# A change to a kernel

A Trainium2 kernel in Tile for eight cores. Each change is traced through the code before it is run; then its result is given, and at the end why.

## The inputs

From the reference program:

~~~python
kernel_name = 'mk_conv_seq_d4_conv_nchw256_d85dd5'
~~~

The reference program's inputs, by name, type and shape, before any split over the cores:

~~~text
x: bfloat16 [1, 256, 64, 64]
L0_conv_Wf: bfloat16 [256, 256]
L0_conv_Wg: bfloat16 [256, 256]
L0_conv_Wh: bfloat16 [256, 256]
L0_conv_Wv: bfloat16 [256, 256]
L0_conv_Wm: bfloat16 [256, 256]
L1_conv_wq: bfloat16 [32, 256]
L1_conv_bq: bfloat16 [32]
L1_conv_wk: bfloat16 [32, 256]
L1_conv_bk: bfloat16 [32]
L1_conv_wv: bfloat16 [256, 256]
L1_conv_bv: bfloat16 [256]
L1_conv_gamma: bfloat16 [1]
L2_conv_Wq: bfloat16 [256, 256]
L2_conv_bq: bfloat16 [256]
L2_conv_Wk: bfloat16 [256, 256]
L2_conv_bk: bfloat16 [256]
L2_conv_Wv: bfloat16 [256, 256]
L2_conv_bv: bfloat16 [256]
L2_conv_Wo: bfloat16 [256, 256]
L2_conv_bo: bfloat16 [256]
L3_conv_g_w: bfloat16 [128, 256]
L3_conv_g_b: bfloat16 [128]
L3_conv_theta_w: bfloat16 [128, 256]
L3_conv_theta_b: bfloat16 [128]
L3_conv_phi_w: bfloat16 [128, 256]
L3_conv_phi_b: bfloat16 [128]
L3_conv_W_w: bfloat16 [256, 128]
L3_conv_W_b: bfloat16 [256]
~~~

## The kernel

This version passes the check below.

~~~python
import concourse.bass as bass
from concourse import mybir
from concourse.kernels.custom_comms.mesh import tile_mesh_allgather_device, tile_mesh_alltoall_device
from concourse.masks import make_identity
AF = mybir.ActivationFunctionType
ALU = mybir.AluOpType
BF = mybir.dt.bfloat16
F32 = mybir.dt.float32
RG = [list(range(8))]
BANK = 2048
KEYS = [0, 1, 2, 3]
def input_shard_spec():
    return {}
class Acc:
    def __init__(self, total, make):
        self.tile = None
        self.total = total
        self.done = 0
        self.make = make
        self.group = None
def when_done(accs, fn):
    g = [len(accs), fn]
    for a in accs:
        a.group = g
def mix(a, b):
    t = [((i + 0.5) / len(a), 0, x) for i, x in enumerate(a)] + [((i + 0.5) / len(b), 1, x) for i, x in enumerate(b)]
    return [x for _, _, x in sorted(t, key=lambda y: y[:2])]
class Kern:
    def __init__(self, tc, ins, outs):
        self.tc, self.nc, self.ins, self.out = tc, tc.nc, ins, outs[0]
        self.queue = []
        self.pending = []
        self.par = 0
        self.posts = []
        self.fill = []
        self.sbanks = ((0, 3), (3, 3))
        self.n = 0
        self.kv = {}
    def name(self, s):
        self.n += 1
        return f"{s}{self.n}"
    def ps(self, bank, shape, dt=F32, nm="m"):
        return self.psum.tile(shape, dt, name=self.name(nm), offset=bank * BANK)
    def sb(self, shape, dt, nm):
        return self.const.tile(shape, dt, name=nm)
    def tmp(self, shape, dt, tag, bufs=2):
        return self.work.tile(shape, dt, name=self.name(tag), tag=tag, bufs=bufs)
    def unit(self, banks):
        nc = self.nc
        S = self.ps(self.sbanks[self.par][0], [128, len(banks) * 512], nm="S")
        self.par ^= 1
        runs = []
        for b, bank in enumerate(banks):
            i = 0
            while i < len(bank):
                j = i + 1
                while j < len(bank) and bank[j]["id"] == bank[i]["id"] and bank[j]["qc"] == bank[j - 1]["qc"] + 128:
                    j += 1
                runs.append((i, b, (j - i) * 128, bank[i]))
                i = j
        for i, b, n, pc in sorted(runs, key=lambda r: (r[0], r[1])):
            o = b * 512 + i * 128
            nc.tensor.matmul(S[:, o : o + n], pc["k"], pc["q"](pc["qc"], n), start=True, stop=True)
        used = sum(len(b) for b in banks) * 128
        P = self.tmp([128, 1536], BF, "P", 4)
        bias = banks[0][0].get("bias")
        if bias is None:
            nc.scalar.activation(P[:, :used], S[:, :used], AF.Exp)
        else:
            nc.scalar.activation(P[:, :used], S[:, :used], AF.Exp, bias=bias)
        self.pending.append([
            (P[:, b * 512 + i * 128 : b * 512 + i * 128 + 128], pc["pv"]) for b, bank in enumerate(banks) for i, pc in enumerate(bank)
        ])
        if len(self.pending) > 2:
            self.pv()
        if self.posts:
            self.posts[0][0] -= 1
            if self.posts[0][0] <= 0:
                self.posts.pop(0)[1]()
        elif self.fill:
            self.fill.pop(0)()
    def pv(self):
        for lhsT, (acc, (lo, hi), rhs) in self.pending.pop(0):
            if acc.tile is None:
                acc.tile = acc.make()
            acc.done += 1
            self.nc.tensor.matmul(acc.tile[:, lo:hi], lhsT, rhs, start=acc.done == 1, stop=acc.done == acc.total)
            if acc.done == acc.total and acc.group:
                acc.group[0] -= 1
                if acc.group[0] == 0:
                    acc.group[1]()
    def emit(self):
        n = self.sbanks[self.par][1]
        k = 1
        while k < min(n, len(self.queue)) and self.queue[k][0].get("bias") is self.queue[0][0].get("bias"):
            k += 1
        u, self.queue = self.queue[:k], self.queue[k:]
        self.unit(u)
    def attend(self, banks):
        self.queue += banks
        while len(self.queue) >= self.sbanks[self.par][1]:
            self.emit()
    def finish(self, accs):
        while any(a.done < a.total for a in accs):
            if self.queue:
                self.emit()
            else:
                self.pv()
    def step(self):
        if self.posts:
            self.posts.pop(0)[1]()
        elif self.queue:
            self.emit()
        else:
            self.pv()
    def need(self, layer, keys):
        for p in keys:
            while (layer, p) not in self.kv:
                self.step()
    def evac_T(self, srcs, dst, bank, rows=128, eng=None):
        nc = self.nc
        pt = self.ps(bank, [128, len(srcs), rows], BF, "pt")
        for i, s in enumerate(srcs):
            nc.tensor.transpose(pt[:, i, :], s, self.ident[:rows, :rows])
        if eng is nc.scalar:
            nc.scalar.copy(dst, pt[:])
        else:
            nc.vector.tensor_copy(dst, pt[:])
    def load_w(self, key, nm, eng=None):
        o, c = self.ins[key].shape
        P = min(o, 128)
        t = self.sb([P, max(1, o // 128), c], BF, nm + "_n")
        (eng or self.nc.sync).dma_start(t[:], self.ins[key][:, :].rearrange("(k p) c -> p k c", p=P))
        return t
    def wT(self, nat, nm, bank, eng=None):
        P, ko, c = nat.shape
        t = self.sb([128, c // 128, ko * P], BF, nm + "T")
        srcs = [nat[:, k, kc * 128 : (kc + 1) * 128] for kc in range(c // 128) for k in range(ko)]
        self.evac_T(srcs, t[:].rearrange("p a (k o) -> p (a k) o", k=ko), bank, P, eng)
        return t
    def col(self, key, nm, rep=1):
        nc = self.nc
        n = self.ins[key].shape[0]
        p = min(n, 128)
        raw = self.sb([p * rep, max(1, n // 128)], BF, nm + "_r")
        for r in range(rep):
            nc.sync.dma_start(raw[r * p : (r + 1) * p, :], self.ins[key][:].rearrange("(k p) -> p k", p=p))
        f = self.sb([p * rep, max(1, n // 128)], F32, nm)
        nc.vector.tensor_copy(f[:], raw[:])
        return f, raw
    def run(self):
        tc = self.tc
        with tc.sbuf_pool(name="const", bufs=1) as self.const, tc.sbuf_pool(name="work", bufs=2) as self.work, tc.psum_pool(
            name="ps", bufs=1
        ) as self.psum:
            with tc.manual_schedule(engines={mybir.EngineType.PE, mybir.EngineType.Activation}):
                self.body()
    def body(self):
        nc, ins = self.nc, self.ins
        sb = self.sb
        Wf = self.load_w("L0_conv_Wf", "Wf", nc.scalar)
        Wg = self.load_w("L0_conv_Wg", "Wg", nc.scalar)
        pid = nc.sync.partition_id()
        xf = ins["x"][0].rearrange("c h w -> c (h w)")
        xs = sb([128, 2, 16, 32], BF, "xs")
        for kc in range(2):
            v = xf[kc * 128 : (kc + 1) * 128, :].rearrange("c (nb n) -> c nb n", n=256)
            nc.sync.dma_start(xs[:, kc], v[:, :, bass.ds(pid * 32, 32)])
        Wh = self.load_w("L0_conv_Wh", "Wh")
        xo = sb([128, 2, 4, 128], BF, "xo")
        for kc in range(2):
            v = xf[kc * 128 : (kc + 1) * 128, :].rearrange("c (p m) -> c p m", p=4)
            nc.sync.dma_start(xo[:, kc], v[:, :, bass.ds(pid * 128, 128)])
        xo = xo[:].rearrange("c k p m -> c k (p m)")
        warm = sb([128, 512], BF, "warm")
        nc.vector.memset(warm[:].bitcast(F32), 0.0)
        self.ident = sb([128, 128], BF, "ident")
        make_identity(nc, self.ident[:])
        KZ = sb([128, 16, 256], BF, "KZ")
        QT = sb([128, 4, 8, 8, 16], BF, "QT")
        kzf = KZ[:].rearrange("p a b -> p (a b)").bitcast(F32)
        qzf = QT[:].rearrange("d p r o n -> d (p r o n)").bitcast(F32)
        nc.vector.memset(kzf[:, 0:512], 0.0)
        nc.vector.memset(qzf[:, 0:512], 0.0)
        nc.vector.memset(kzf[:, 512:2048], 0.0)
        nc.gpsimd.memset(qzf[:, 512:2048], 0.0)
        V0 = sb([128, 2, 16, 33], BF, "V0")
        nc.gpsimd.memset(V0[:, :, :, 32:33], 1.0)
        s0 = 32.0 ** -0.5
        def spin(n):
            pw = self.ps(5, [128, 512])
            for i in range(n):
                nc.tensor.matmul(pw[:], warm[:, 0:128], warm[:], start=True, stop=True)
        spin(4)
        WfT = self.wT(Wf, "Wf", 0, nc.scalar)
        WgT = self.wT(Wg, "Wg", 1)
        spin(5)
        def qproj(p, hf, bank, split=False):
            pq = self.ps(bank, [32, 16, 32])
            for nb in range(16):
                for kc in range(2):
                    o = p * 64 + hf * 32
                    nc.tensor.matmul(pq[:, nb], xs[:, kc, nb], WfT[:, kc, o : o + 32], start=kc == 0, stop=kc == 1)
            dst = QT[0:32, p, hf * 4 : hf * 4 + 4].rearrange("d r o n -> d (r o) n")
            src = pq[:].rearrange("d n x -> d x n")
            if split:
                nc.scalar.activation(dst[:, 0:16], src[:, 0:16], AF.Copy, scale=s0)
                nc.vector.tensor_scalar(dst[:, 16:32], src[:, 16:32], s0, None, ALU.mult)
            else:
                nc.vector.tensor_scalar(dst, src, s0, None, ALU.mult)
        def kproj(i, bank, split=False):
            pk = self.ps(bank, [32, 2, 256])
            for j in range(2):
                for kc in range(2):
                    nc.tensor.matmul(pk[:, j], xs[:, kc, 2 * i + j], WgT[:, kc, :], start=kc == 0, stop=kc == 1)
            dst = KZ[0:32, 2 * i : 2 * i + 2, :]
            if split:
                nc.scalar.copy(dst[:, 0], pk[:, 0])
                nc.vector.tensor_copy(dst[:, 1], pk[:, 1])
            else:
                nc.vector.tensor_copy(dst, pk[:])
        W = {}
        def vprep():
            W["h"] = self.wT(Wh, "Wh", 6)
        def vproj(oc, bank):
            pv = self.ps(bank, [128, 16, 32])
            for kc in range(2):
                nc.tensor.matmul(
                    pv[:].rearrange("o a b -> o (a b)"),
                    W["h"][:, kc, oc * 128 : (oc + 1) * 128],
                    xs[:, kc].rearrange("c a b -> c (a b)"),
                    start=kc == 0, stop=kc == 1,
                )
            nc.vector.tensor_copy(V0[:, oc, :, 0:32], pv[:])
        qproj(0, 0, 6, True)
        kproj(0, 7, True)
        vprep()
        def pre1():
            kproj(1, 7)
            vproj(0, 6)
        def pre2():
            kproj(2, 7)
            vproj(1, 6)
        stats = sb([128, 56], F32, "stats")
        wnat = {}
        for key, nm in (
            ("L0_conv_Wv", "Wv0"), ("L0_conv_Wm", "Wm0"), ("L1_conv_wq", "wq1"), ("L1_conv_wk", "wk1"), ("L1_conv_wv", "wv1"),
        ):
            wnat[nm] = self.load_w(key, nm)
        W["bk1"], _ = self.col("L1_conv_bk", "bk1", 4)
        bv1, _ = self.col("L1_conv_bv", "bv1")
        gr = sb([128, 1], BF, "gam_r")
        nc.sync.dma_start(gr[:], ins["L1_conv_gamma"][:].unsqueeze(0).broadcast_to([128, 1]))
        for key, nm in (
            ("L2_conv_Wq", "q2"), ("L2_conv_Wk", "k2"), ("L2_conv_Wv", "v2"), ("L2_conv_Wo", "o2"),
            ("L3_conv_theta_w", "t3"), ("L3_conv_phi_w", "p3"), ("L3_conv_g_w", "g3"), ("L3_conv_W_w", "w3"),
        ):
            wnat[nm] = self.load_w(key, nm)
        def prep_out0a():
            W["v0"] = self.wT(wnat["Wv0"], "Wv0", 7)
        def prep_out0b():
            t = sb([128, 2, 256], BF, "WvmT")
            pw = self.ps(7, [128, 2, 256])
            for hd in range(2):
                for m in range(2):
                    nc.tensor.matmul(pw[:, hd], wnat["Wm0"][:, m, hd * 128 : (hd + 1) * 128], W["v0"][:, m, :], start=m == 0, stop=m == 1)
            nc.vector.tensor_copy(t[:], pw[:])
            W["vm"] = t
        def rep4(nm, out):
            def f():
                t = self.wT(wnat[nm], nm, 7)
                r = sb([128, 2, 4, 32], BF, nm + "r")
                for i in range(4):
                    nc.vector.tensor_copy(r[:, :, i, :], t[:])
                W[out] = r
            return f
        def prep1b():
            gm = sb([128, 1], F32, "gam")
            nc.vector.tensor_copy(gm[:], gr[:])
            gbv = sb([128, 2], F32, "gbv")
            nc.vector.tensor_scalar(gbv[:], bv1[:], gm[:, 0:1], None, ALU.mult)
            W["gam"], W["gbv"] = gm, gbv
        def prepw(nm, out=None):
            def f():
                W[out or nm] = self.wT(wnat[nm], nm, 7)
            return f
        def bias_through(nm, wT, b, braw, n):
            pb = self.ps(7, [128, 2])
            for ch in range(2):
                for kc in range(n):
                    nc.tensor.matmul(pb[:, ch : ch + 1], wT[:, kc, ch * 128 : (ch + 1) * 128], braw[:, kc : kc + 1], start=kc == 0, stop=kc == n - 1)
            t = sb([128, 2], F32, nm)
            nc.vector.tensor_tensor(t[:], pb[:], b[:], ALU.add)
            return t
        def prep2():
            W["bq2"], _ = self.col("L2_conv_bq", "bq2")
            _, bvr = self.col("L2_conv_bv", "bv2")
            bo, _ = self.col("L2_conv_bo", "bo2")
            W["bo2"] = bias_through("bo2p", W["o2"], bo, bvr, 2)
        def prep3():
            W["bt3"], _ = self.col("L3_conv_theta_b", "bt3")
            _, bgr = self.col("L3_conv_g_b", "bg3")
            bw, _ = self.col("L3_conv_W_b", "bw3")
            W["bo3"] = bias_through("bo3p", W["w3"], bw, bgr, 1)
        self.fill = [pre1, pre2] + [lambda i=i: kproj(i, 7) for i in range(3, 8)] + [
            lambda: qproj(0, 1, 7),
            prep_out0a, prep_out0b, prep1b, rep4("wq1", "q1"), rep4("wk1", "k1"), prepw("wv1", "v1"),
            lambda: qproj(1, 0, 7), lambda: qproj(1, 1, 7),
            prepw("q2"), prepw("k2"), prepw("v2"),
            lambda: qproj(2, 0, 7), lambda: qproj(2, 1, 7),
            prepw("o2"), prep2, prepw("t3"), prepw("p3"), prepw("g3"), prepw("w3"), prep3,
            lambda: qproj(3, 0, 7), lambda: qproj(3, 1, 7),
        ]
        fills = {1: 16, 2: 21, 3: 30}
        nfill = len(self.fill)
        X = {i: sb([128, 2, 512], F32, f"X{i}") for i in (1, 2, 3)}
        XB = {i: sb([128, 2, 512], BF, f"XB{i}") for i in (1, 2, 3)}
        q1 = sb([128, 512], BF, "q1t")
        q2 = sb([128, 2, 512], BF, "q2t")
        q3 = sb([128, 512], BF, "q3t")
        kv = self.kv
        sh3 = sb([128, 1], F32, "sh3")
        nc.gpsimd.memset(sh3[:], -24.0)
        def gather(key, blocks, src, w):
            n = len(blocks)
            dst = sb([128, 8, n, w], BF, self.name("kv"))
            tile_mesh_allgather_device(
                self.tc, dst[:].rearrange("p r n w -> p r (n w)"), src[:].rearrange("p n w -> p (n w)"),
                "R p f -> S p R f", replica_groups=RG,
            )
            for i, p in enumerate(blocks):
                kv[key, p] = dst[:, :, i, :]
        def rng(blocks):
            return slice(blocks[0] * 128, blocks[-1] * 128 + 128)
        def proj1(p):
            xb, sl = XB[1], rng([p])
            src = sb([128, 1, 386], BF, f"kvs1_{p}")
            nc.gpsimd.memset(src[:, :, 384:386], 1.0)
            pp = self.ps(7, [128, 384])
            for kc in range(2):
                nc.tensor.matmul(pp[:, 0:128], W["q1"][:, kc].rearrange("c a b -> c (a b)"), xb[:, kc, sl], start=kc == 0, stop=kc == 1)
            for kc in range(2):
                nc.tensor.matmul(pp[:, 128:384], xb[:, kc, sl], W["v1"][:, kc, :], start=kc == 0, stop=kc == 1)
            nc.vector.tensor_copy(src[:, 0, 0:384], pp[:])
            gather(1, [p], src, 386)
        def projq1(p):
            sl = rng([p])
            pp = self.ps(7, [128, 128])
            for kc in range(2):
                nc.tensor.matmul(pp[:], W["k1"][:, kc].rearrange("c a b -> c (a b)"), XB[1][:, kc, sl], start=kc == 0, stop=kc == 1)
            nc.vector.tensor_scalar(q1[:, sl], pp[:], W["bk1"][:, 0:1], None, ALU.add)
            for ch in range(2):
                nc.vector.tensor_scalar(X[1][:, ch, sl], X[1][:, ch, sl], W["gbv"][:, ch : ch + 1], None, ALU.add)
        def proj2(p):
            sl, xb = rng([p]), XB[2]
            src = sb([128, 516], BF, self.name("kvs2_"))
            vv = src[:, 256:516].rearrange("p (h e) -> p h e", e=65)
            nc.gpsimd.memset(vv[:, :, 64:65], 1.0)
            pp = self.ps(7, [128, 512])
            for hp in range(2):
                for kc in range(2):
                    nc.tensor.matmul(pp[:, hp * 128 : hp * 128 + 128], W["k2"][:, kc, hp * 128 : hp * 128 + 128], xb[:, kc, sl], start=kc == 0, stop=kc == 1)
            for kc in range(2):
                nc.tensor.matmul(pp[:, 256:512], xb[:, kc, sl], W["v2"][:, kc, :], start=kc == 0, stop=kc == 1)
            nc.vector.tensor_copy(src[:, 0:256], pp[:, 0:256])
            nc.vector.tensor_copy(vv[:, :, 0:64], pp[:, 256:512].rearrange("p (h e) -> p h e", e=64))
            dst = sb([128, 8, 516], BF, f"kv2_{p}")
            tile_mesh_allgather_device(self.tc, dst[:], src[:], "R p f -> S p R f", replica_groups=RG)
            kv[2, p] = dst
        def projq2(blocks):
            nb, sl, xb = len(blocks), rng(blocks), XB[2]
            pp = self.ps(7, [128, 2, nb * 128])
            for ch in range(2):
                for kc in range(2):
                    nc.tensor.matmul(pp[:, ch], W["q2"][:, kc, ch * 128 : ch * 128 + 128], xb[:, kc, sl], start=kc == 0, stop=kc == 1)
            for ch in range(2):
                nc.vector.tensor_scalar(q2[:, ch, sl], pp[:, ch], W["bq2"][:, ch : ch + 1], 0.125, ALU.add, ALU.mult)
            for ch in range(2):
                nc.vector.tensor_scalar(X[2][:, ch, sl], X[2][:, ch, sl], W["bo2"][:, ch : ch + 1], None, ALU.add)
        def proj3(blocks):
            nb, sl, xb = len(blocks), rng(blocks), XB[3]
            src = sb([128, nb, 258], BF, self.name("kvs3_"))
            nc.gpsimd.memset(src[:, :, 256:258], 1.0)
            pp = self.ps(7, [128, 2, nb, 128])
            for kc in range(2):
                nc.tensor.matmul(pp[:, 0].rearrange("p n t -> p (n t)"), W["p3"][:, kc, :], xb[:, kc, sl], start=kc == 0, stop=kc == 1)
            for i, p in enumerate(blocks):
                for kc in range(2):
                    nc.tensor.matmul(pp[:, 1, i], xb[:, kc, rng([p])], W["g3"][:, kc, :], start=kc == 0, stop=kc == 1)
            nc.vector.tensor_copy(src[:, :, 0:256].rearrange("p n (a t) -> p a n t", a=2), pp[:])
            gather(3, blocks, src, 258)
        def projq3(blocks):
            nb, sl, xb = len(blocks), rng(blocks), XB[3]
            pp = self.ps(7, [128, nb * 128])
            for kc in range(2):
                nc.tensor.matmul(pp[:], W["t3"][:, kc, :], xb[:, kc, sl], start=kc == 0, stop=kc == 1)
            nc.vector.tensor_scalar(q3[:, sl], pp[:], W["bt3"][:, 0:1], None, ALU.add)
            for ch in range(2):
                nc.vector.tensor_scalar(X[3][:, ch, sl], X[3][:, ch, sl], W["bo3"][:, ch : ch + 1], None, ALU.add)
        def l0_banks(p, abank):
            acc = Acc(256, lambda: self.ps(abank, [128, 8 * 33], nm="acc"))
            banks = []
            for half in range(2):
                for nb in range(16):
                    for oc in range(2):
                        bank = []
                        for b in range(4):
                            r = half * 4 + b
                            bank.append(dict(
                                id=(nb, oc), k=KZ[:, nb, oc * 128 : oc * 128 + 128],
                                q=lambda c, n: QT[:, p].rearrange("d r o n -> d (r o n)")[:, c : c + n], qc=r * 128,
                                pv=(acc, (r * 33, r * 33 + 33), V0[:, oc, nb, :]),
                            ))
                        banks.append(bank)
            return acc, banks
        def l0_post(p, acc):
            sl = rng([p])
            zo = sb([128, 8, 32], BF, f"zo{p}")
            zT = sb([128, 2, 128], BF, f"zT{p}")
            def s0():
                av = acc.tile[:].rearrange("q (r e) -> q r e", e=33)
                st = stats[:, p * 8 : p * 8 + 8]
                nc.vector.tensor_copy(st, av[:, :, 32])
                rc = self.tmp([128, 8], F32, "rc")
                nc.vector.reciprocal(rc[:], st)
                z = sb([128, 8, 32], BF, f"z{p}")
                nc.vector.tensor_tensor(z[:], av[:, :, 0:32], rc[:].unsqueeze(2).broadcast_to([128, 8, 32]), ALU.mult)
                tile_mesh_alltoall_device(self.tc, zo[:], z[:], replica_groups=RG)
            def s1():
                zf = zo[:].rearrange("q r e -> q (r e)")
                self.evac_T([zf[:, 0:128], zf[:, 128:256]], zT[:], 7)
            def s2():
                pp = self.ps(7, [128, 2, 128])
                for ch in range(2):
                    for kc in range(2):
                        nc.tensor.matmul(pp[:, ch], W["vm"][:, kc, ch * 128 : ch * 128 + 128], zT[:, kc, :], start=kc == 0, stop=kc == 1)
                nc.vector.tensor_tensor(XB[1][:, :, sl], pp[:], xo[:, :, sl], ALU.add)
                nc.vector.tensor_tensor(X[1][:, :, sl], pp[:], xo[:, :, sl], ALU.add)
            s0()
            self.posts += [[3, s1], [1, s2], [1, lambda: proj1(p)], [1, lambda: projq1(p)]]
        def l1_acc(bank):
            return Acc(32, lambda: self.ps(bank, [128, 257], nm="acc"))
        def l1_banks(accs, keys):
            self.need(1, keys)
            pieces = [(p, r, qb) for p in keys for r in range(8) for qb in accs]
            banks = []
            for i in range(0, len(pieces), 4):
                j = len(banks) % 4
                bank = []
                for p, r, qb in pieces[i : i + 4]:
                    t = kv[1, p][:, r]
                    bank.append(dict(
                        id=(p, r), k=t[32 * j : 32 * j + 32, 0:128],
                        q=lambda c, n, j=j: q1[32 * j : 32 * j + 32, c : c + n], qc=qb * 128,
                        pv=(accs[qb], (0, 257), t[:, 128:385]),
                    ))
                banks.append(bank)
            return banks
        def l1_post(qb, acc):
            sl = rng([qb])
            on = sb([128, 256], BF, self.name("on1"))
            def s0():
                t = acc.tile
                st = stats[:, 32 + qb : 33 + qb]
                rc = self.tmp([128, 8], F32, "rc")
                nc.vector.tensor_copy(st, t[:, 256:257])
                nc.vector.reciprocal(rc[:, 0:1], st)
                nc.vector.tensor_scalar(on[:], t[:, 0:256], rc[:, 0:1], None, ALU.mult)
            def s1():
                pt = self.ps(7, [128, 2, 128], BF, "pt")
                for ch in range(2):
                    nc.tensor.transpose(pt[:, ch], on[:, ch * 128 : ch * 128 + 128], self.ident[:])
                nc.vector.scalar_tensor_tensor(XB[2][:, :, sl], pt[:], W["gam"][:, 0:1], X[1][:, :, sl], ALU.mult, ALU.add)
                nc.vector.scalar_tensor_tensor(X[2][:, :, sl], pt[:], W["gam"][:, 0:1], X[1][:, :, sl], ALU.mult, ALU.add)
            s0()
            self.posts += [[1, s1], [1, lambda: proj2(qb)], [1, lambda: projq2([qb])]]
        def l2_acc(bank):
            return Acc(128, lambda: self.ps(bank, [128, 260], nm="acc"))
        def l2_banks(acc, qb, keys):
            self.need(2, keys)
            banks = []
            for p in keys:
                for hp in range(2):
                    for g in range(2):
                        for hh in range(2):
                            bank = []
                            for r in range(g * 4, g * 4 + 4):
                                t = kv[2, p][:, r]
                                h = hp * 2 + hh
                                bank.append(dict(
                                    id=(hh, p, r), k=t[64 * hh : 64 * hh + 64, hp * 128 : hp * 128 + 128],
                                    q=lambda c, n, hh=hh, hp=hp: q2[64 * hh : 64 * hh + 64, hp, c : c + n], qc=qb * 128,
                                    pv=(acc, (h * 65, h * 65 + 65), t[:, 256 + h * 65 : 321 + h * 65]),
                                ))
                            banks.append(bank)
            return banks
        def l2_post(acc, qb):
            sl = rng([qb])
            on = sb([128, 4, 64], BF, f"on2_{qb}")
            oT = sb([128, 2, 128], BF, f"oT{qb}")
            def s0():
                av = acc.tile[:].rearrange("q (h e) -> q h e", e=65)
                st = stats[:, 36 + qb * 4 : 40 + qb * 4]
                nc.vector.tensor_copy(st, av[:, :, 64])
                rc = self.tmp([128, 8], F32, "rc")
                nc.vector.reciprocal(rc[:, 0:4], st)
                nc.vector.tensor_tensor(on[:], av[:, :, 0:64], rc[:, 0:4].unsqueeze(2).broadcast_to([128, 4, 64]), ALU.mult)
            def s1():
                of = on[:].rearrange("q h e -> q (h e)")
                self.evac_T([of[:, 0:128], of[:, 128:256]], oT[:], 7)
            def s2():
                pp = self.ps(7, [128, 2, 128])
                for ch in range(2):
                    for kc in range(2):
                        nc.tensor.matmul(pp[:, ch], W["o2"][:, kc, ch * 128 : ch * 128 + 128], oT[:, kc, :], start=kc == 0, stop=kc == 1)
                nc.vector.tensor_tensor(XB[3][:, :, sl], pp[:], X[2][:, :, sl], ALU.add)
                nc.vector.tensor_tensor(X[3][:, :, sl], pp[:], X[2][:, :, sl], ALU.add)
            s0()
            self.posts += [[1, s1], [1, s2], [1, lambda: proj3([qb])], [1, lambda: projq3([qb])]]
        def l3_acc(bank, nb):
            return Acc(nb * 32, lambda: self.ps(bank, [128, nb * 129], nm="acc"))
        def l3_banks(acc, blocks, keys):
            self.need(3, keys)
            pieces = []
            for p in keys:
                for r in range(8):
                    t = kv[3, p][:, r]
                    for i, qb in enumerate(blocks):
                        pieces.append(dict(
                            id=(p, r), k=t[:, 0:128], q=lambda c, m: q3[:, c : c + m], qc=qb * 128,
                            bias=sh3[:, 0:1], pv=(acc, (i * 129, i * 129 + 129), t[:, 128:257]),
                        ))
            return [pieces[i : i + 4] for i in range(0, len(pieces), 4)]
        def l3_post(acc, blocks):
            nb, sl = len(blocks), rng(blocks)
            n = nb * 128
            on = sb([128, nb, 128], BF, self.name("on3"))
            yT = sb([128, nb, 128], BF, self.name("yT"))
            def s0():
                av = acc.tile[:].rearrange("q (i e) -> q i e", e=129)
                st = stats[:, 52 + blocks[0] : 52 + blocks[0] + nb]
                nc.vector.tensor_copy(st, av[:, :, 128])
                rc = self.tmp([128, 8], F32, "rc")
                nc.vector.reciprocal(rc[:, 0:nb], st)
                nc.vector.tensor_tensor(on[:], av[:, :, 0:128], rc[:, 0:nb].unsqueeze(2).broadcast_to([128, nb, 128]), ALU.mult)
            def s1():
                self.evac_T([on[:, i] for i in range(nb)], yT[:], 7)
            def s2():
                pp = self.ps(7, [128, 2, n])
                for ch in range(2):
                    nc.tensor.matmul(pp[:, ch], W["w3"][:, 0, ch * 128 : ch * 128 + 128], yT[:].rearrange("p i t -> p (i t)"), start=True, stop=True)
                of = self.out[0].rearrange("c h w -> c (h w)")
                for ch in range(2):
                    for i, p in enumerate(blocks):
                        xc = sb([128, 128], BF, self.name("xc"))
                        nc.vector.tensor_tensor(xc[:], pp[:, ch, i * 128 : i * 128 + 128], X[3][:, ch, rng([p])], ALU.add)
                        xg = sb([128, 8, 128], BF, self.name("xg"))
                        tile_mesh_allgather_device(self.tc, xg[:], xc[:], "R p f -> S p R f", replica_groups=RG)
                        nc.sync.dma_start(of[ch * 128 : ch * 128 + 128, p * 1024 : p * 1024 + 1024], xg[:].rearrange("p r f -> p (r f)"))
            s0()
            self.posts += [[1, s1], [1, s2]]
        L0 = {}
        for p in range(3):
            acc, banks = l0_banks(p, 6)
            when_done([acc], lambda p=p, acc=acc: l0_post(p, acc))
            self.attend(banks)
            while nfill - len(self.fill) < fills[p + 1]:
                self.fill.pop(0)()
        while self.queue:
            self.emit()
        self.sbanks = ((0, 2), (2, 2))
        acc, banks = l0_banks(3, 4)
        when_done([acc], lambda acc=acc: l0_post(3, acc))
        a = {0: l1_acc(5), 1: l1_acc(6), 2: l1_acc(4), 3: l1_acc(5)}
        for qb in range(4):
            when_done([a[qb]], lambda qb=qb: l1_post(qb, a[qb]))
        pick = lambda *q: {i: a[i] for i in q}
        self.attend(banks[:16])
        b01 = l1_banks(pick(0, 1), [0, 1])
        self.attend(mix(banks[16:], b01[:4]))
        self.finish([acc])
        self.attend(b01[4:])
        self.attend(l1_banks(pick(0, 1), [2]))
        self.attend(l1_banks(pick(2), [0, 1, 2]))
        for qb in range(3):
            self.attend(l1_banks(pick(qb), [3]))
        self.attend(l1_banks(pick(3), KEYS))
        c = {0: l2_acc(6), 1: l2_acc(5), 2: l2_acc(6), 3: l2_acc(5)}
        for qb in range(4):
            when_done([c[qb]], lambda qb=qb: l2_post(c[qb], qb))
        self.finish([a[3]])
        while self.queue:
            self.emit()
        self.sbanks = ((0, 3), (3, 2))
        self.par = 0
        for keys in ([0], [1], [2]):
            self.attend(l2_banks(c[0], 0, keys))
        self.attend(l2_banks(c[1], 1, [0, 1, 2]))
        self.attend(l2_banks(c[0], 0, [3]))
        self.attend(l2_banks(c[1], 1, [3]))
        self.attend(l2_banks(c[2], 2, KEYS))
        c01, c2, c3 = l3_acc(6, 2), l3_acc(5, 1), l3_acc(6, 1)
        for acc, bl in ((c01, [0, 1]), (c2, [2]), (c3, [3])):
            when_done([acc], lambda acc=acc, bl=bl: l3_post(acc, bl))
        last = l2_banks(c[3], 3, KEYS)
        self.attend(last[:8])
        self.attend(mix(last[8:], l3_banks(c01, [0, 1], [0, 1])))
        self.finish([c[3]])
        self.attend(l3_banks(c01, [0, 1], [2]))
        self.attend(l3_banks(c2, [2], [0, 1, 2]))
        self.attend(l3_banks(c01, [0, 1], [3]))
        self.attend(l3_banks(c2, [2], [3]))
        self.attend(l3_banks(c3, [3], KEYS))
        self.finish([c3])
        while self.posts:
            self.step()
def kernel(tc, ins, outs):
    Kern(tc, ins, outs).run()
~~~

## The check

Each version is built for the chip and then run in the instruction-level simulator with its race detector on. The run must end, and the outputs must be finite and agree with the reference within bounds. A version can fail by a data race, a semaphore race, a deadlock, NaN or inf, wrong values, a read of memory that it has not written, or a refusal by the build. The simulator fills memory that was never written with NaN and refuses most reads of bytes that still belong to an earlier tile. Tile gives a tile its slot at its first write; tiles of one tag take their slots in the order in which the code first writes them, while other ready work may be reordered; a deadlock over slots is found when the kernel is built.

## Change 1, to the kernel above

~~~diff
--- before.py
+++ after.py
@@ -36,6 +36,8 @@
         self.sbanks = ((0, 3), (3, 3))
         self.n = 0
         self.kv = {}
+        self.lag = 3
+        self.misc = 7
     def name(self, s):
         self.n += 1
         return f"{s}{self.n}"
@@ -62,7 +64,7 @@
             o = b * 512 + i * 128
             nc.tensor.matmul(S[:, o : o + n], pc["k"], pc["q"](pc["qc"], n), start=True, stop=True)
         used = sum(len(b) for b in banks) * 128
-        P = self.tmp([128, 1536], BF, "P", 4)
+        P = self.tmp([128, 1536], BF, "P", 5)
         bias = banks[0][0].get("bias")
         if bias is None:
             nc.scalar.activation(P[:, :used], S[:, :used], AF.Exp)
@@ -71,7 +73,7 @@
         self.pending.append([
             (P[:, b * 512 + i * 128 : b * 512 + i * 128 + 128], pc["pv"]) for b, bank in enumerate(banks) for i, pc in enumerate(bank)
         ])
-        if len(self.pending) > 2:
+        if len(self.pending) > self.lag:
             self.pv()
         if self.posts:
             self.posts[0][0] -= 1
@@ -145,15 +147,17 @@
         raw = self.sb([p * rep, max(1, n // 128)], BF, nm + "_r")
         for r in range(rep):
             nc.sync.dma_start(raw[r * p : (r + 1) * p, :], self.ins[key][:].rearrange("(k p) -> p k", p=p))
-        f = self.sb([p * rep, max(1, n // 128)], F32, nm)
-        nc.vector.tensor_copy(f[:], raw[:])
-        return f, raw
+        def f32():
+            f = self.sb([p * rep, max(1, n // 128)], F32, nm)
+            nc.vector.tensor_copy(f[:], raw[:])
+            return f
+        return raw, f32
     def run(self):
         tc = self.tc
         with tc.sbuf_pool(name="const", bufs=1) as self.const, tc.sbuf_pool(name="work", bufs=2) as self.work, tc.psum_pool(
             name="ps", bufs=1
         ) as self.psum:
-            with tc.manual_schedule(engines={mybir.EngineType.PE, mybir.EngineType.Activation}):
+            with tc.manual_schedule(engines={mybir.EngineType.PE, mybir.EngineType.Activation, mybir.EngineType.DVE}):
                 self.body()
     def body(self):
         nc, ins = self.nc, self.ins
@@ -195,33 +199,39 @@
         WfT = self.wT(Wf, "Wf", 0, nc.scalar)
         WgT = self.wT(Wg, "Wg", 1)
         spin(5)
-        def qproj(p, hf, bank, split=False):
-            pq = self.ps(bank, [32, 16, 32])
-            for nb in range(16):
+        def qproj(p, bank=None):
+            pq = self.ps(bank or self.misc, [128, 4, 64])
+            for g in range(4):
                 for kc in range(2):
-                    o = p * 64 + hf * 32
-                    nc.tensor.matmul(pq[:, nb], xs[:, kc, nb], WfT[:, kc, o : o + 32], start=kc == 0, stop=kc == 1)
-            dst = QT[0:32, p, hf * 4 : hf * 4 + 4].rearrange("d r o n -> d (r o) n")
-            src = pq[:].rearrange("d n x -> d x n")
-            if split:
-                nc.scalar.activation(dst[:, 0:16], src[:, 0:16], AF.Copy, scale=s0)
-                nc.vector.tensor_scalar(dst[:, 16:32], src[:, 16:32], s0, None, ALU.mult)
+                    nc.tensor.matmul(pq[:, g], xs[:, kc, 4 * g : 4 * g + 4, :], WfT[:, kc, p * 64 : p * 64 + 64], start=kc == 0, stop=kc == 1)
+            return pq
+        def qevac(p, pq, j, hf, eng):
+            dst = QT[0:32, p].rearrange("d r o (g j) -> d j (r o) g", j=4)[:, j]
+            src = pq[32 * j : 32 * j + 32].rearrange("d g x -> d x g")
+            if hf is not None:
+                dst, src = dst[:, hf * 32 : hf * 32 + 32], src[:, hf * 32 : hf * 32 + 32]
+            if eng is nc.scalar:
+                nc.scalar.activation(dst, src, AF.Copy, scale=s0)
             else:
                 nc.vector.tensor_scalar(dst, src, s0, None, ALU.mult)
-        def kproj(i, bank, split=False):
-            pk = self.ps(bank, [32, 2, 256])
-            for j in range(2):
-                for kc in range(2):
-                    nc.tensor.matmul(pk[:, j], xs[:, kc, 2 * i + j], WgT[:, kc, :], start=kc == 0, stop=kc == 1)
-            dst = KZ[0:32, 2 * i : 2 * i + 2, :]
-            if split:
-                nc.scalar.copy(dst[:, 0], pk[:, 0])
-                nc.vector.tensor_copy(dst[:, 1], pk[:, 1])
+        def qfull(p):
+            pq = qproj(p)
+            for j in range(4):
+                qevac(p, pq, j, None, nc.vector)
+        def kproj(g, bank=None):
+            pk = self.ps(bank or self.misc, [128, 256])
+            for kc in range(2):
+                nc.tensor.matmul(pk[:], xs[:, kc, 4 * g : 4 * g + 4, :], WgT[:, kc, :], start=kc == 0, stop=kc == 1)
+            return pk
+        def kevac(g, pk, j, eng):
+            dst, src = KZ[0:32, 4 * g + j, :], pk[32 * j : 32 * j + 32, :]
+            if eng is nc.scalar:
+                nc.scalar.copy(dst, src)
             else:
-                nc.vector.tensor_copy(dst, pk[:])
+                nc.vector.tensor_copy(dst, src)
         W = {}
         def vprep():
-            W["h"] = self.wT(Wh, "Wh", 6)
+            W["h"] = self.wT(Wh, "Wh", 7)
         def vproj(oc, bank):
             pv = self.ps(bank, [128, 16, 32])
             for kc in range(2):
@@ -232,23 +242,35 @@
                     start=kc == 0, stop=kc == 1,
                 )
             nc.vector.tensor_copy(V0[:, oc, :, 0:32], pv[:])
-        qproj(0, 0, 6, True)
-        kproj(0, 7, True)
-        vprep()
+        pq = qproj(0, 6)
+        pk = kproj(0, 7)
+        for j in range(4):
+            qevac(0, pq, j, 0, nc.scalar if j < 2 else nc.vector)
+        kevac(0, pk, 0, nc.scalar)
+        kevac(0, pk, 1, nc.vector)
+        def pre0():
+            kevac(0, pk, 2, nc.vector)
+            kevac(0, pk, 3, nc.vector)
+            vprep()
+        def pre4():
+            for j in range(4):
+                qevac(0, pq, j, 1, nc.vector)
         def pre1():
-            kproj(1, 7)
-            vproj(0, 6)
-        def pre2():
-            kproj(2, 7)
-            vproj(1, 6)
+            vproj(0, 7)
+            vproj(1, 7)
+            self.lag = 2
+        def kmore(g):
+            pk = kproj(g, 7)
+            for j in range(4):
+                kevac(g, pk, j, nc.vector)
         stats = sb([128, 56], F32, "stats")
         wnat = {}
         for key, nm in (
             ("L0_conv_Wv", "Wv0"), ("L0_conv_Wm", "Wm0"), ("L1_conv_wq", "wq1"), ("L1_conv_wk", "wk1"), ("L1_conv_wv", "wv1"),
         ):
             wnat[nm] = self.load_w(key, nm)
-        W["bk1"], _ = self.col("L1_conv_bk", "bk1", 4)
-        bv1, _ = self.col("L1_conv_bv", "bv1")
+        bk1 = self.col("L1_conv_bk", "bk1", 4)
+        bv1 = self.col("L1_conv_bv", "bv1")
         gr = sb([128, 1], BF, "gam_r")
         nc.sync.dma_start(gr[:], ins["L1_conv_gamma"][:].unsqueeze(0).broadcast_to([128, 1]))
         for key, nm in (
@@ -257,10 +279,10 @@
         ):
             wnat[nm] = self.load_w(key, nm)
         def prep_out0a():
-            W["v0"] = self.wT(wnat["Wv0"], "Wv0", 7)
+            W["v0"] = self.wT(wnat["Wv0"], "Wv0", self.misc)
         def prep_out0b():
             t = sb([128, 2, 256], BF, "WvmT")
-            pw = self.ps(7, [128, 2, 256])
+            pw = self.ps(self.misc, [128, 2, 256])
             for hd in range(2):
                 for m in range(2):
                     nc.tensor.matmul(pw[:, hd], wnat["Wm0"][:, m, hd * 128 : (hd + 1) * 128], W["v0"][:, m, :], start=m == 0, stop=m == 1)
@@ -268,24 +290,28 @@
             W["vm"] = t
         def rep4(nm, out):
             def f():
-                t = self.wT(wnat[nm], nm, 7)
+                t = self.wT(wnat[nm], nm, self.misc)
                 r = sb([128, 2, 4, 32], BF, nm + "r")
                 for i in range(4):
                     nc.vector.tensor_copy(r[:, :, i, :], t[:])
                 W[out] = r
             return f
+        cols = {k: self.col(*a) for k, a in dict(
+            bq2=("L2_conv_bq", "bq2"), bv2=("L2_conv_bv", "bv2"), bo2=("L2_conv_bo", "bo2"),
+            bt3=("L3_conv_theta_b", "bt3"), bg3=("L3_conv_g_b", "bg3"), bw3=("L3_conv_W_b", "bw3"),
+        ).items()}
         def prep1b():
             gm = sb([128, 1], F32, "gam")
             nc.vector.tensor_copy(gm[:], gr[:])
             gbv = sb([128, 2], F32, "gbv")
-            nc.vector.tensor_scalar(gbv[:], bv1[:], gm[:, 0:1], None, ALU.mult)
-            W["gam"], W["gbv"] = gm, gbv
+            nc.vector.tensor_scalar(gbv[:], bv1[0][:], gm[:, 0:1], None, ALU.mult)
+            W["gam"], W["gbv"], W["bk1"] = gm, gbv, bk1[1]()
         def prepw(nm, out=None):
             def f():
-                W[out or nm] = self.wT(wnat[nm], nm, 7)
+                W[out or nm] = self.wT(wnat[nm], nm, self.misc)
             return f
         def bias_through(nm, wT, b, braw, n):
-            pb = self.ps(7, [128, 2])
+            pb = self.ps(self.misc, [128, 2])
             for ch in range(2):
                 for kc in range(n):
                     nc.tensor.matmul(pb[:, ch : ch + 1], wT[:, kc, ch * 128 : (ch + 1) * 128], braw[:, kc : kc + 1], start=kc == 0, stop=kc == n - 1)
@@ -293,25 +319,18 @@
             nc.vector.tensor_tensor(t[:], pb[:], b[:], ALU.add)
             return t
         def prep2():
-            W["bq2"], _ = self.col("L2_conv_bq", "bq2")
-            _, bvr = self.col("L2_conv_bv", "bv2")
-            bo, _ = self.col("L2_conv_bo", "bo2")
-            W["bo2"] = bias_through("bo2p", W["o2"], bo, bvr, 2)
+            W["bq2"] = cols["bq2"][1]()
+            W["bo2"] = bias_through("bo2p", W["o2"], cols["bo2"][1](), cols["bv2"][0], 2)
         def prep3():
-            W["bt3"], _ = self.col("L3_conv_theta_b", "bt3")
-            _, bgr = self.col("L3_conv_g_b", "bg3")
-            bw, _ = self.col("L3_conv_W_b", "bw3")
-            W["bo3"] = bias_through("bo3p", W["w3"], bw, bgr, 1)
-        self.fill = [pre1, pre2] + [lambda i=i: kproj(i, 7) for i in range(3, 8)] + [
-            lambda: qproj(0, 1, 7),
-            prep_out0a, prep_out0b, prep1b, rep4("wq1", "q1"), rep4("wk1", "k1"), prepw("wv1", "v1"),
-            lambda: qproj(1, 0, 7), lambda: qproj(1, 1, 7),
-            prepw("q2"), prepw("k2"), prepw("v2"),
-            lambda: qproj(2, 0, 7), lambda: qproj(2, 1, 7),
-            prepw("o2"), prep2, prepw("t3"), prepw("p3"), prepw("g3"), prepw("w3"), prep3,
-            lambda: qproj(3, 0, 7), lambda: qproj(3, 1, 7),
+            W["bt3"] = cols["bt3"][1]()
+            W["bo3"] = bias_through("bo3p", W["w3"], cols["bw3"][1](), cols["bg3"][0], 1)
+        self.fill = [
+            pre0, lambda: kmore(1), pre1, lambda: kmore(2), pre4, lambda: None, lambda: kmore(3), lambda: None,
+            prep_out0a, prep_out0b, prep1b, rep4("wq1", "q1"), rep4("wk1", "k1"), prepw("wv1", "v1"), lambda: qfull(1),
+            prepw("q2"), prepw("k2"), prepw("v2"), lambda: qfull(2),
+            prepw("o2"), prep2, prepw("t3"), prepw("p3"), prepw("g3"), prepw("w3"), prep3, lambda: qfull(3),
         ]
-        fills = {1: 16, 2: 21, 3: 30}
+        fills = {1: 15, 2: 19, 3: 27}
         nfill = len(self.fill)
         X = {i: sb([128, 2, 512], F32, f"X{i}") for i in (1, 2, 3)}
         XB = {i: sb([128, 2, 512], BF, f"XB{i}") for i in (1, 2, 3)}
@@ -336,7 +355,7 @@
             xb, sl = XB[1], rng([p])
             src = sb([128, 1, 386], BF, f"kvs1_{p}")
             nc.gpsimd.memset(src[:, :, 384:386], 1.0)
-            pp = self.ps(7, [128, 384])
+            pp = self.ps(self.misc, [128, 384])
             for kc in range(2):
                 nc.tensor.matmul(pp[:, 0:128], W["q1"][:, kc].rearrange("c a b -> c (a b)"), xb[:, kc, sl], start=kc == 0, stop=kc == 1)
             for kc in range(2):
@@ -345,7 +364,7 @@
             gather(1, [p], src, 386)
         def projq1(p):
             sl = rng([p])
-            pp = self.ps(7, [128, 128])
+            pp = self.ps(self.misc, [128, 128])
             for kc in range(2):
                 nc.tensor.matmul(pp[:], W["k1"][:, kc].rearrange("c a b -> c (a b)"), XB[1][:, kc, sl], start=kc == 0, stop=kc == 1)
             nc.vector.tensor_scalar(q1[:, sl], pp[:], W["bk1"][:, 0:1], None, ALU.add)
@@ -356,7 +375,7 @@
             src = sb([128, 516], BF, self.name("kvs2_"))
             vv = src[:, 256:516].rearrange("p (h e) -> p h e", e=65)
             nc.gpsimd.memset(vv[:, :, 64:65], 1.0)
-            pp = self.ps(7, [128, 512])
+            pp = self.ps(self.misc, [128, 512])
             for hp in range(2):
                 for kc in range(2):
                     nc.tensor.matmul(pp[:, hp * 128 : hp * 128 + 128], W["k2"][:, kc, hp * 128 : hp * 128 + 128], xb[:, kc, sl], start=kc == 0, stop=kc == 1)
@@ -369,7 +388,7 @@
             kv[2, p] = dst
         def projq2(blocks):
             nb, sl, xb = len(blocks), rng(blocks), XB[2]
-            pp = self.ps(7, [128, 2, nb * 128])
+            pp = self.ps(self.misc, [128, 2, nb * 128])
             for ch in range(2):
                 for kc in range(2):
                     nc.tensor.matmul(pp[:, ch], W["q2"][:, kc, ch * 128 : ch * 128 + 128], xb[:, kc, sl], start=kc == 0, stop=kc == 1)
@@ -381,7 +400,7 @@
             nb, sl, xb = len(blocks), rng(blocks), XB[3]
             src = sb([128, nb, 258], BF, self.name("kvs3_"))
             nc.gpsimd.memset(src[:, :, 256:258], 1.0)
-            pp = self.ps(7, [128, 2, nb, 128])
+            pp = self.ps(self.misc, [128, 2, nb, 128])
             for kc in range(2):
                 nc.tensor.matmul(pp[:, 0].rearrange("p n t -> p (n t)"), W["p3"][:, kc, :], xb[:, kc, sl], start=kc == 0, stop=kc == 1)
             for i, p in enumerate(blocks):
@@ -391,14 +410,18 @@
             gather(3, blocks, src, 258)
         def projq3(blocks):
             nb, sl, xb = len(blocks), rng(blocks), XB[3]
-            pp = self.ps(7, [128, nb * 128])
+            pp = self.ps(self.misc, [128, nb * 128])
             for kc in range(2):
                 nc.tensor.matmul(pp[:], W["t3"][:, kc, :], xb[:, kc, sl], start=kc == 0, stop=kc == 1)
             nc.vector.tensor_scalar(q3[:, sl], pp[:], W["bt3"][:, 0:1], None, ALU.add)
             for ch in range(2):
                 nc.vector.tensor_scalar(X[3][:, ch, sl], X[3][:, ch, sl], W["bo3"][:, ch : ch + 1], None, ALU.add)
         def l0_banks(p, abank):
-            acc = Acc(256, lambda: self.ps(abank, [128, 8 * 33], nm="acc"))
+            def make():
+                if p < 3:
+                    self.misc = 13 - abank
+                return self.ps(abank, [128, 8 * 33], nm="acc")
+            acc = Acc(256, make)
             banks = []
             for half in range(2):
                 for nb in range(16):
@@ -420,17 +443,17 @@
             def s0():
                 av = acc.tile[:].rearrange("q (r e) -> q r e", e=33)
                 st = stats[:, p * 8 : p * 8 + 8]
-                nc.vector.tensor_copy(st, av[:, :, 32])
                 rc = self.tmp([128, 8], F32, "rc")
-                nc.vector.reciprocal(rc[:], st)
+                nc.vector.reciprocal(rc[:], av[:, :, 32])
                 z = sb([128, 8, 32], BF, f"z{p}")
                 nc.vector.tensor_tensor(z[:], av[:, :, 0:32], rc[:].unsqueeze(2).broadcast_to([128, 8, 32]), ALU.mult)
+                nc.vector.tensor_copy(st, rc[:])
                 tile_mesh_alltoall_device(self.tc, zo[:], z[:], replica_groups=RG)
             def s1():
                 zf = zo[:].rearrange("q r e -> q (r e)")
-                self.evac_T([zf[:, 0:128], zf[:, 128:256]], zT[:], 7)
+                self.evac_T([zf[:, 0:128], zf[:, 128:256]], zT[:], self.misc)
             def s2():
-                pp = self.ps(7, [128, 2, 128])
+                pp = self.ps(self.misc, [128, 2, 128])
                 for ch in range(2):
                     for kc in range(2):
                         nc.tensor.matmul(pp[:, ch], W["vm"][:, kc, ch * 128 : ch * 128 + 128], zT[:, kc, :], start=kc == 0, stop=kc == 1)
@@ -463,11 +486,11 @@
                 t = acc.tile
                 st = stats[:, 32 + qb : 33 + qb]
                 rc = self.tmp([128, 8], F32, "rc")
-                nc.vector.tensor_copy(st, t[:, 256:257])
-                nc.vector.reciprocal(rc[:, 0:1], st)
+                nc.vector.reciprocal(rc[:, 0:1], t[:, 256:257])
                 nc.vector.tensor_scalar(on[:], t[:, 0:256], rc[:, 0:1], None, ALU.mult)
+                nc.vector.tensor_copy(st, rc[:, 0:1])
             def s1():
-                pt = self.ps(7, [128, 2, 128], BF, "pt")
+                pt = self.ps(self.misc, [128, 2, 128], BF, "pt")
                 for ch in range(2):
                     nc.tensor.transpose(pt[:, ch], on[:, ch * 128 : ch * 128 + 128], self.ident[:])
                 nc.vector.scalar_tensor_tensor(XB[2][:, :, sl], pt[:], W["gam"][:, 0:1], X[1][:, :, sl], ALU.mult, ALU.add)
@@ -501,15 +524,15 @@
             def s0():
                 av = acc.tile[:].rearrange("q (h e) -> q h e", e=65)
                 st = stats[:, 36 + qb * 4 : 40 + qb * 4]
-                nc.vector.tensor_copy(st, av[:, :, 64])
                 rc = self.tmp([128, 8], F32, "rc")
-                nc.vector.reciprocal(rc[:, 0:4], st)
+                nc.vector.reciprocal(rc[:, 0:4], av[:, :, 64])
                 nc.vector.tensor_tensor(on[:], av[:, :, 0:64], rc[:, 0:4].unsqueeze(2).broadcast_to([128, 4, 64]), ALU.mult)
+                nc.vector.tensor_copy(st, rc[:, 0:4])
             def s1():
                 of = on[:].rearrange("q h e -> q (h e)")
-                self.evac_T([of[:, 0:128], of[:, 128:256]], oT[:], 7)
+                self.evac_T([of[:, 0:128], of[:, 128:256]], oT[:], self.misc)
             def s2():
-                pp = self.ps(7, [128, 2, 128])
+                pp = self.ps(self.misc, [128, 2, 128])
                 for ch in range(2):
                     for kc in range(2):
                         nc.tensor.matmul(pp[:, ch], W["o2"][:, kc, ch * 128 : ch * 128 + 128], oT[:, kc, :], start=kc == 0, stop=kc == 1)
@@ -539,29 +562,35 @@
             def s0():
                 av = acc.tile[:].rearrange("q (i e) -> q i e", e=129)
                 st = stats[:, 52 + blocks[0] : 52 + blocks[0] + nb]
-                nc.vector.tensor_copy(st, av[:, :, 128])
                 rc = self.tmp([128, 8], F32, "rc")
-                nc.vector.reciprocal(rc[:, 0:nb], st)
+                nc.vector.reciprocal(rc[:, 0:nb], av[:, :, 128])
                 nc.vector.tensor_tensor(on[:], av[:, :, 0:128], rc[:, 0:nb].unsqueeze(2).broadcast_to([128, nb, 128]), ALU.mult)
+                nc.vector.tensor_copy(st, rc[:, 0:nb])
             def s1():
-                self.evac_T([on[:, i] for i in range(nb)], yT[:], 7)
+                self.evac_T([on[:, i] for i in range(nb)], yT[:], self.misc)
             def s2():
-                pp = self.ps(7, [128, 2, n])
+                pp = self.ps(self.misc, [128, 2, n])
                 for ch in range(2):
                     nc.tensor.matmul(pp[:, ch], W["w3"][:, 0, ch * 128 : ch * 128 + 128], yT[:].rearrange("p i t -> p (i t)"), start=True, stop=True)
                 of = self.out[0].rearrange("c h w -> c (h w)")
-                for ch in range(2):
-                    for i, p in enumerate(blocks):
+                parts = []
+                for i, p in enumerate(blocks):
+                    for ch in range(2):
                         xc = sb([128, 128], BF, self.name("xc"))
                         nc.vector.tensor_tensor(xc[:], pp[:, ch, i * 128 : i * 128 + 128], X[3][:, ch, rng([p])], ALU.add)
-                        xg = sb([128, 8, 128], BF, self.name("xg"))
-                        tile_mesh_allgather_device(self.tc, xg[:], xc[:], "R p f -> S p R f", replica_groups=RG)
-                        nc.sync.dma_start(of[ch * 128 : ch * 128 + 128, p * 1024 : p * 1024 + 1024], xg[:].rearrange("p r f -> p (r f)"))
+                        parts.append((sb([128, 8, 128], BF, self.name("xg")), xc, ch, p))
+                with self.tc.collective(replica_groups=RG, shared_outs=[g[:] for g, _, _, _ in parts], sems=len(parts)) as cc:
+                    for sem, (g, xc, _, _) in zip(cc.sems, parts):
+                        cc.remote_dma_broadcast_einops(g[:], xc[:], remote_sem=sem, repeat="R p f -> S p R f")
+                    for sem, (g, xc, ch, p) in zip(cc.sems, parts):
+                        cc.wait_inc(sem, 16, acquire=[g[:]])
+                for g, _, ch, p in parts:
+                    nc.sync.dma_start(of[ch * 128 : ch * 128 + 128, p * 1024 : p * 1024 + 1024], g[:].rearrange("p r f -> p (r f)"))
             s0()
             self.posts += [[1, s1], [1, s2]]
         L0 = {}
         for p in range(3):
-            acc, banks = l0_banks(p, 6)
+            acc, banks = l0_banks(p, (6, 7, 6)[p])
             when_done([acc], lambda p=p, acc=acc: l0_post(p, acc))
             self.attend(banks)
             while nfill - len(self.fill) < fills[p + 1]:
~~~

### Trace

1. The diff, in order.
 - `__init__`: adds `self.lag = 3` and `self.misc = 7`, a PV delay and a PSUM bank number.
 - `unit`: tag `P` goes from 4 to 5 buffers, and `pv()` runs when `len(self.pending) > self.lag`.
 - `col`: returns the raw bf16 tile and a deferred `f32()` cast.
 - `run`: DVE joins PE and Activation in `manual_schedule`.
 - `qproj`/`qevac`/`kproj`/`kevac`: 128-partition projections into one bank, drained in four 32-partition strips into `QT` and `KZ`.
 - Start-up: `pq = qproj(0, 6)`, `pk = kproj(0, 7)`; the rest of their drains move into `pre4` and `pre0`. `vprep` uses bank 7, and `pre1` does both `vproj` calls and sets `lag = 2`.
 - Fill list and `fills` counts are rewritten. Weight preparation and later projections use `self.misc`.
 - `l0_banks`: `make()` sets `misc = 13 - abank`; accumulators sit in banks 6, 7, 6.
 - `s0` of each post: reciprocal directly from PSUM, then `stats` receives `rc`.
 - `l3_post.s2`: one `tc.collective` with `len(parts)` semaphores replaces separate gathers.

2. Tag `P`. The largest backlog occurs while `lag` is 3: three pending units plus the new one make four live tiles, against 5 buffers. At unit 4 `pending` reaches 4 and one is popped, so later backlogs stay at 4 or less. No slot wait on `P` points forward. The extra buffer is 1536 * 2 = 3072 bytes per partition, a small growth.

3. `qproj` shapes. `xs[:, kc, 4 * g : 4 * g + 4, :]` is 4*32 = 128 stationary columns and the moving operand is 64 columns, so `pq[:, g]` is [128, 64]. Four of these are 256 fp32, or 1 KiB, within one bank. The row is j*32+d for `nb = 4g+j`. The destination splits its 16-wide last dim as `(g j)`, giving the same nb, and x runs over `(r o)` = 64. For `hf` 0, x 0..31 covers r 0..3. The mapping is right.

4. `qevac` reads partitions 32j..32j+31 and writes 0..31. Could different start quadrants be illegal? The Trainium skill on VectorE treats an input and output in unlike quadrants as something that may hold an instruction; its hang condition needs two SBUF tensor inputs. Here there is one PSUM input, so the condition does not apply. The destination is bf16 in SBUF, which is allowed here.

5. First readers of `KZ`. Each unit takes three banks, ordered nb 0 0 1 | 1 2 2 | 3 3 4 | 4 5 5 | 6 6 7 | 7 8 8 | 9 9 10 | 10 11 11 | 12 12 13. Before unit 1, strips 0 and 1 exist. `pre0` after unit 1 supplies 2 and 3; `kmore(1)` after unit 2 supplies 4..7 before unit 3; `kmore(2)` after unit 4 supplies 8..11 before unit 6; `kmore(3)` is fill 7, after unit 7, before unit 9. All are written before being read. Half 1 of `QT` is first read at bank 32, in unit 11, and `pre4` is fill 5. `V0` is written by `pre1` after unit 3, before the first `pv`.

6. Bank 7 at start-up. `pk` is written, strips 0 and 1 drained, then `pre0` drains 2 and 3 on DVE before `vprep` writes bank 7 on PE. Those DVE reads depend only on the earlier `kproj(0)`. Later bank-7 users (`kmore(1)`, `vproj(0)`, `vproj(1)`) each drain within their own fill. This closes.

7. Bank 6 at start-up. `pq = qproj(0, 6)` writes it; the loop with `qevac(0, pq, j, 0, ...)` reads half 0. The last reads are `qevac(0, pq, j, 1, nc.vector)` in `pre4`. Who else takes bank 6? `l0_banks(p, (6, 7, 6)[p])` gives p = 0 the accumulator bank 6, created in `pv()` by `acc.make()`. Does that come before or after `pre4`?

8. Hand run of `unit`, where the `pv` test precedes `self.fill.pop(0)()` and `posts` is empty.
 - Unit 1: pending 1, fill `pre0`.
 - Unit 2: pending 2, fill `kmore(1)`.
 - Unit 3: pending 3, 3 > 3 is false, fill `pre1`, lag becomes 2.
 - Unit 4: pending 4 > 2, so `pv()` runs: `acc.tile = acc.make()` in bank 6, and matmuls start on it. Then fill `kmore(2)`.
 - Unit 5: S matmuls, another `pv()`, then fill `pre4`.
 Even with lag left at 3, 4 > 3 would create the accumulator in unit 4. So the accumulator's first write precedes the last reads of `pq` in the code.

9. Could the order still be satisfied at run time? The accumulator can take bank 6 only when `pq` is released, and `pq`'s release depends on all its accessors, including the four DVE reads of `pre4`. Those reads need only `qproj(0, 6)`, so a freely scheduled DVE could run them early. But DVE is now in `manual_schedule`, so it keeps code order.
 - PE order: unit 4 S matmuls, accumulator matmuls in bank 6, `kproj(2, 7)` matmuls.
 - DVE order: `pre1` copies, four `kevac(2, ...)` copies, then the four `pre4` reads of `pq`.

10. The cycle: the PE accumulator matmul waits for `pq`'s release; that waits for the DVE reads in `pre4`; those sit behind `kevac(2, ...)` on DVE; `kevac(2, ...)` waits for `kproj(2, 7)` on PE; that sits behind the accumulator matmul. Every edge is a data dependency, a slot wait or fixed engine order, so no schedule breaks it. The one alternative is that the pool hands out a fixed-offset slot without waiting. Then the `pre4` reads would meet the accumulator's bytes, which would be a read fault instead. The slot rule of the check favours the wait.

11. Remaining places. At the p = 0 to 1 change, the final `pv` of p = 0 runs `s0`, reading bank 6, before bank 7's accumulator is made and `misc` becomes 6; earlier bank-7 users have already emitted their drains. The p = 2 change swaps back the same way. For p = 3, `misc` stays 7, clear of banks 4, 5 and 6.

12. `col`: `bk1[1]()` runs in `prep1b`, before any `projq1`; `cols` is built before `prep2` and `prep3`. `bv1[0][:]` is bf16 raw data used as a tensor input, and the scalar `gm` is fp32, which is legal for VectorE. `stats` is not read in the printed code, so the changed contents harm nothing.

13. `l3_post.s2`: four sends for `[0, 1]`, two for the others, each with its own semaphore and a wait of 16. The body of `tc.collective` is not printed, so nothing is claimed about it; it lies far after unit 5.

14. Weighing: the bank 6 overlap between the parked `pq` and the first accumulator is certain on every schedule, and is met at unit 4, while the kernel is being built. The forecast is a deadlock over slots; a stale-tile read is the lesser possibility, if the slot is not waited for.

Verdict before the run: it deadlocks (chance of passing: 5 in 100).

### Result

The version deadlocked.

~~~text
concourse.bass_interp.DeadlockException: Deadlock detected!
Tile acc19_284 (needed by I-285, InstMatmult from kernel.py::89) is waiting for a slot of tag 'offset=12288 bytes=2048 bufs=1 align_bytes=32' of pool 'ps' (bufs=1); all of that tag's slots are held by m5_159.
If the tiles on a line above must be live at the same time, raise bufs= for their tag or give some of them another tag.
If tiles on the same bytes must be live at the same time, give one of them other bytes, for example with offset= or a larger ring window.
Core 0, ins I-286, InstMatmult from kernel.py::89 deadlocked waiting for instruction I-285, InstMatmult from kernel.py::89 to start in instruction I-286
Core 0, ins I-287, InstMatmult from kernel.py::89 deadlocked waiting for instruction I-286, InstMatmult from kernel.py::89 to start in instruction I-287
~~~

## Trying a fix

Steps 7 to 10 found this. acc19_284 is the first accumulator, made in unit 4; m5_159 is pq, holding bank 6 (offset 12288 = 6 * 2048) for pre4. A repair must put pre4 before unit 4's pv() and its kmore(2); pre1, unit 3's fill, suffices.

~~~diff
--- before.py
+++ after.py
@@ -259,4 +259,5 @@
             vproj(0, 7)
             vproj(1, 7)
+            pre4()
             self.lag = 2
         def kmore(g):
@@ -326,5 +327,5 @@
             W["bo3"] = bias_through("bo3p", W["w3"], cols["bw3"][1](), cols["bg3"][0], 1)
         self.fill = [
-            pre0, lambda: kmore(1), pre1, lambda: kmore(2), pre4, lambda: None, lambda: kmore(3), lambda: None,
+            pre0, lambda: kmore(1), pre1, lambda: kmore(2), lambda: None, lambda: None, lambda: kmore(3), lambda: None,
             prep_out0a, prep_out0b, prep1b, rep4("wq1", "q1"), rep4("wk1", "k1"), prepw("wv1", "v1"), lambda: qfull(1),
             prepw("q2"), prepw("k2"), prepw("v2"), lambda: qfull(2),
~~~

The four last reads of pq now precede the accumulator in code and on DVE, and need only qproj(0, 6), so bank 6 is released without PE work behind the accumulator. The empty fill keeps the counts 15, 19 and 27 and the places of the kmore calls; no space is added. The bank swaps between 6 and 7 recount cleanly. The risk left is a hidden second fault, chiefly in the new collective of l3_post, whose body is not printed. Chance of passing: 84 in 100.

The patched version passed the check.

The patched version passed, but was not run on a chip: issuing `pq`'s last reads in unit 3 cures the fault, and no second one showed. It gives up draining half 1 of `pq` as late as unit 5; the rest of the change stays. The first text's "must put pre4 before unit 4's pv()" is too strong: by the code, swapping `kmore(2)` and `pre4` in the fill list would also break the cycle, since the four reads would then wait for no PE work behind the accumulator, and `kmore(2)` would still precede unit 6. That was not run.

## Why change 1 failed

The rule, from the message and the engine order in the code: with one slot per bank, a manually ordered engine must issue the old tile's last reads before anything that depends on the new tile's first write, whether through data or through another engine's fixed order. Before the change, each start-up tile of bank 6 was drained in the call that filled it, and DVE was not under `manual_schedule`.

On a chip. The build stops while the instructions are being ordered, so no program exists and nothing reaches a chip.

The trace in hindsight. Steps 7 to 10 decided it.

Step 2, "The largest backlog occurs while `lag` is 3", is false: four entries are first pending in unit 4, after `pre1` in unit 3 set `lag` to 2. Four live tiles against 5 buffers still holds.

Step 4, "treats an input and output in unlike quadrants as something that may hold", is false: the skill page compares an input's start quadrant with that of the last input from the same memory, and an output's with that of the last output into it. Its hang conclusion stands.

The first result settles step 10's alternative: the slot is waited for. The patched version's pass includes step 13's collective, whose body is not printed.

To carry over. When a change parks a PSUM tile for later draining and puts an engine under manual order, find the unit in which the bank's next tile is first written, and check that no read of the parked tile is queued behind work that waits for that write, directly or through another engine's order.
